# A change to a kernel

A Trainium2 kernel in raw Bass. Each change is traced through the code before it is run; then its result is given, and at the end why.

## The inputs

From the reference program:

~~~python
kernel_name = 'mk_hybrid_d1_jaxref_r4_1f7057'
~~~

The reference program's inputs, by name, type and shape:

~~~text
L0_attn_a_x: float32 [16, 512, 256]
L0_attn_a_Wq: float32 [256, 256]
L0_attn_a_bq: float32 [256]
L0_attn_a_Wk: float32 [256, 256]
L0_attn_a_bk: float32 [256]
L0_attn_a_Wv: float32 [256, 256]
L0_attn_a_bv: float32 [256]
L0_attn_a_Wo: float32 [256, 256]
L0_attn_a_bo: float32 [256]
L0_attn_b_Wqkv: float32 [256, 768]
L0_attn_b_Wo: float32 [256, 256]
L0_ffn_g_info: float32 [12, 2, 256]
L0_ffn_W_qkv: float32 [256, 768]
L0_ffn_W_proj: float32 [256, 256]
L0_ffn_b_proj: float32 [256]
~~~

## The kernel

This version passes the check below. Parts that the changes do not touch are left out, as marked.

~~~python
from contextlib import ExitStack
import concourse.bass as bass
from concourse import mybir
F32 = mybir.dt.float32
BF16 = mybir.dt.bfloat16
ALU = mybir.AluOpType
ACT = mybir.ActivationFunctionType
AX = mybir.AxisListType
P = 128
NB = 16
L = 512
D = 256
H = 16
DH = D // H
T = L // P
KT = D // P
G = 4
NG = H // G
# ... lines 19 to 21 left out
PARTS = 6 * DH
# ... lines 23 to 26 left out
AHEAD = 6
BIG = float(2.0 ** 100)
CAUSAL, SPLIT, ROTARY = "causal", "split", "rotary"
STAGES = [CAUSAL, SPLIT, ROTARY, SPLIT]
Q_BLOCKS = [0, 0, 0, 1, 1, 2]
# ... lines 32 to 53 stand in the diff
def chunks_of(slot):
    g, c, pair = slot // G, slot % G // 2, slot % 2
    return [(G * g + 2 * pair + i, c) for i in range(2)]
def values_of(slot):
    n = slot - 2
    return (0, n // T, n % T) if n >= 0 else (-1, NG - 1, T + n)
def turns_of(kind, b, slot, place=None):
    first, second = TURNS.get(slot, ([], []))
    turns = first + second if place is None else (first, second)[place]
    return [t for t in turns if b + t[1] < NB and (t[0] not in ("ex", "xo") or kind == SPLIT)]
def max_head(b, slot):
    h = slot + AHEAD
# ... lines 66 to 71 left out
class Batch:
# ... lines 73 to 78 left out
    def one(self):
        return bass.ds(self.index(), 1)
# ... lines 81 to 85 left out
def wait_before(eng, sem, b, base, still=None):
    if not isinstance(b, int) or b + base:
        wait_reg(eng, sem, b + base, still)
def wait_reg(eng, sem, value, still=None):
    eng.wait_ge(sem, value)
    if still is not None and not isinstance(value, int):
        eng.sem_inc(still, 1)
class Count:
    def __init__(self, sem, labels, step=1):
        self.sem, self.step = sem, step
        self.at = {lab: (i + 1) * step for i, lab in enumerate(labels)}
        assert len(self.at) == len(labels)
    def after(self, B, *label):
        lab = lambda n: (B.s, n) + label
        if B.turn is None:
            return self.at[lab(B.n)]
        second = self.at[lab(B.n + 2)]
        d = self.at[lab(B.n + 4)] - second
        c = second - d
        assert c > 0 and all(self.at.get(lab(B.n + 2 * i), c) == c + d * i for i in range(LOOPS))
        return B.turn * d + c
    def wait(self, eng, B, *label, still=None):
        if B.turn is None and B.n < 0:
            return
        wait_reg(eng, self.sem, self.after(B, *label), still)
    def wait_earlier(self, eng, B, back, *label):
        v = self.after(B, *label) - self.step * back
        if B.turn is None and v <= 0:
            return
        eng.wait_ge(self.sem, v)
    def position(self, B, *label):
        return self.at[(B.s, B.n) + label] // self.step - 1
def steps_of(per_body, first=None, last=None):
    out = []
    for s, kind in enumerate(STAGES):
        if first:
            out += [(s, 0) + lab for lab in first(kind)]
        for b in range(NB):
            out += [(s, b + off) + lab for off, lab in per_body(kind, b)]
        if last:
            out += [(s, NB - 1) + lab for lab in last(kind)]
    return out
def hybrid_blocks(nc, x_in, w, consts, out):
    ctx = ExitStack()
    with ctx:
        def sb(name, shape, dt=F32):
            return ctx.enter_context(nc.sbuf_tensor(name, shape, dt))
        def ps(name, shape):
            return ctx.enter_context(nc.psum_tensor(name, shape, F32))
        def sem(name):
            return ctx.enter_context(nc.semaphore(name))
        xs = [x_in] + [nc.dram_tensor(f"x_after_{s}", (NB, L, D), F32, kind="Internal").ap() for s in range(3)] + [out]
# ... lines 138 to 151 left out
        cos_t = sb("cos_t", [P, L])
        sin_t = sb("sin_t", [P, L])
        ident = sb("ident", [P, P])
# ... lines 155 to 159 left out
        reg_big = sb("reg_big", [P, NB * T])
        x_new = sb("x_new", [P, T, D])
        bn = sb("bn", [P, T, 6])
        mean_var = sb("mean_var", [P, T, 2])
        var_eps = sb("var_eps", [P, T])
        rstd = sb("rstd", [P, T])
# ... lines 166 to 173 stand in the diff
        qx = [sb(f"qx{i}", [P, H, XW], BF16) for i in range(2)]
        values = [sb(f"values{i}", [P, T, H, VW]) for i in range(2)]
        neg_max = sb("neg_max", [P, G, T])
        shift_parts = sb("shift_parts", [P, 2, G * T], BF16)
# ... lines 178 to 187 stand in the diff
        x_half = sb("x_half", [P, G])
        x_out = sb("x_out", [P, G, DH])
        att = [sb(f"att{i}", [P, T, D]) for i in range(2)]
        att_t = sb("att_t", [P, KT, L])
        x_res = sb("x_res", [P, T, D])
# ... lines 193 to 208 left out
        turn_ps = ps("turn_ps", [P, L])
# ... lines 210 to 215 left out
        turn_full = Count(sem("turn_full"), steps_of(*turn_args))
        turn_free = Count(sem("turn_free"), steps_of(*turn_args))
# ... lines 218 to 227 left out
        sm_full = Count(sem("scores_full"), steps_of(*max_args))
        max_done = Count(sem("max_done"), steps_of(*max_args))
# ... lines 230 to 232 left out
        st_full = Count(sem("scores_t_full"), steps_of(*chunks))
        exp_done = Count(sem("exp_done"), steps_of(*chunks))
        pv_done = Count(sem("pv_done"), steps_of(*tiles))
        o_taken = Count(sem("o_taken"), steps_of(*groups))
        o_inv = Count(sem("o_inv"), steps_of(*groups))
# ... lines 238 to 240 left out
        shift_high = Count(sem("shift_high"), steps_of(*shift_args))
        shift_ready = Count(sem("shift_ready"), steps_of(*shift_args))
        shift_in = Count(sem("shift_in"), steps_of(*shift_args), 16)
        nexts = (lambda kind, b: [(1, ())] if b + 1 < NB else [], lambda kind: [()])
        x_loaded = Count(sem("x_loaded"), steps_of(*nexts), 16)
        bn_done = Count(sem("bn_done"), steps_of(*nexts))
        stats_done = Count(sem("stats_done"), steps_of(*nexts))
        eps_done = Count(sem("eps_done"), steps_of(*nexts))
        rstd_done = Count(sem("rstd_done"), steps_of(*nexts))
        xn_done = Count(sem("xn_done"), steps_of(*nexts))
        qx_done = Count(sem("qx_done"), steps_of(*nexts))
        def of_next(items):
# ... lines 253 to 261 stand in the diff
        stored = Count(sem("stored"), steps_of(lambda kind, b: [(-1, ())], None, lambda kind: [()]), 16)
        xmax_exp = Count(sem("extra_exp"), steps_of(lambda kind, b: [(0, (g,)) for g in range(NG)] if kind == SPLIT else []))
        extra_steps = Count(sem("extra_steps"), steps_of(
            lambda kind, b: [(0, (g, i)) for g in range(NG) for i in range(3)] if kind == SPLIT else []))
        consts_in = sem("consts_in")
# ... lines 267 to 276 left out
        still = sem("passed")
        block = ctx.enter_context(nc.Block())
        def run_stage(eng, s, first, body, finish):
            first(Batch(s, 0))
            body(Batch(s, 0))
            with eng.Fori(0, LOOPS, 1) as i:
                body(Batch(s, 1, i))
                body(Batch(s, 2, i))
            body(Batch(s, NB - 1))
            finish(Batch(s, NB - 1))
        def stage_start(eng, s):
            if s:
                eng.wait_ge(stored.sem, 16 * (NB + 1) * s)
# ... lines 290 to 296 stand in the diff
                   for k in (CAUSAL, SPLIT, ROTARY)}
        loads += weights[CAUSAL] + weights[SPLIT]
        loads.append((wq_class[:, :, :], w["wq_class"].rearrange("(k p) n -> p k n", p=P)))
        for tile, name in ((qk_bias, "qk_bias"), (v_bias, "v_bias"), (o_bias[CAUSAL], "o_bias_causal"),
                           (o_bias[SPLIT], "o_bias_split"), (guide, "guide")):
            loads.append((tile[:, :], w[name]))
        for tile, name in ((cos_t, "cos"), (sin_t, "sin"), (ident, "ident"), (ident_b, "ident_b"),
# ... lines 304 to 310 left out
        def _(sp):
            for dst, src in loads:
                sp.dma_start(dst, src).then_inc(consts_in, 16)
            stage_start(sp, 0)
            def load_x(B):
                xn_done.wait(sp, B + (-1), still=still)
                sp.dma_start(x_new[:, :, :],
                             xs[B.s][B.one()].rearrange("a (t p) d -> p (a t) d", p=P)).then_inc(x_loaded.sem, 16)
            def load_stack(B, q):
# ... lines 320 to 332 stand in the diff
                        qx_done.wait(sp, B + (-2), still=still)
                rows = SHIFT if kind == SPLIT else PARTS
                for g in range(NG):
                    if B.n:
                        sm_full.wait(sp, B + (-1), G * g, 0, still=still)
                    sp.dma_start(tile[B.n % 2][0:rows, G * g:G * (g + 1), :],
                                 dram[B.one(), 0:rows, G * g:G * (g + 1)].rearrange("a r h t -> (a r) h t")).then_inc(here[g].sem, 16)
            def load_residual(B):
# ... lines 341 to 350 stand in the diff
                load_stack(B, False)
            def body(B):
                nxt = B.n + 1 < NB
                if nxt:
# ... lines 355 to 371 stand in the diff
                    stage_start(sp, s)
                if s == 1:
                    for dst, src in weights[ROTARY]:
                        sp.dma_start(dst, src).then_inc(rotary_in, 16)
                if kind == SPLIT:
                    base = NB * n_class
                    def class_batch(b, base=base):
                        wait_before(sp, c_xn, b, base, still)
                        sp.dma_start(x_new[:, :, :],
                                     xs[s][bass.ds(b, 1)].rearrange("a (t p) d -> p (a t) d", p=P)).then_inc(c_x, 16)
                    over_batches(sp, class_batch)
                    sp.wait_ge(c_rtc, n_class + 1)
                    sp.dma_start(mask_d.rearrange("k (b t) -> (k b) t", t=P).rearrange("(a c) t -> c a t", a=2),
                                 class_t[:, :, :]).then_inc(c_dram, 16)
                    sp.wait_ge(c_dram, 16 * (n_class + 1))
                    n = 0
                    for r in range(4):
                        dram = q_stack_d if r < 2 else k_stack_d
                        for h in range(H):
                            sp.dma_start(dram[:, MASK + r % 2, h, :],
                                         mask_d[r].rearrange("(b t) -> b t", b=NB)).then_inc(c_masks, 16)
                            n += 1
                    n_class += 1
                    sp.wait_ge(c_masks, 16 * n * n_class)
                run_stage(sp, s, first, body, finish)
            sp.wait_ge(stored.sem, 16 * (NB + 1) * len(STAGES))
        @block.gpsimd
        def _(pool):
            for i in range(2):
                nc.gpsimd.memset(values[i][:, :, :, DH:DH + 1], 1.0).then_inc(preset, 1)
# ... lines 402 to 457 stand in the diff
                if kind == ROTARY:
                    pool.sem_inc(res_biased.sem, 1)
                else:
                    nc.gpsimd.tensor_tensor(x_res[:, :, :], x_res[:, :, :],
# ... lines 462 to 479 stand in the diff
                    stage_start(pool, s)
                if kind == SPLIT:
                    base = NB * n_class
                    if n_class == 0:
                        pool.wait_ge(g_step, 2)
                        nc.gpsimd.tensor_tensor(norms[:, 0:H], norms[:, H:2 * H], minus_half[:, 0:H], ALU.pow).then_inc(g_step, 1)
                    def class_batch(b, base=base):
                        wait_reg(pool, c_stats, b + (base + 1), still)
                        nc.gpsimd.tensor_scalar(var_eps[:, :], mean_var[:, :, 1], EPS, None, ALU.add).then_inc(c_eps, 1)
                        wait_reg(pool, c_eps, b + (base + 1), still)
                        nc.gpsimd.tensor_tensor(rstd[:, :], var_eps[:, :], minus_half[:, 0:T], ALU.pow).then_inc(c_rstd, 1)
                        wait_reg(pool, c_rstd, b + (base + 1), still)
                        wait_before(pool, c_tr, b, base, still)
                        for t in range(T):
                            last = nc.gpsimd.tensor_scalar(xn[:, t, :], x_new[:, t, :], mean_var[:, t, 0:1],
                                                           rstd[:, t:t + 1], ALU.subtract, ALU.mult)
                        last.then_inc(c_xn, 1)
                        wait_reg(pool, c_norm, b + (base + 1), still)
                        nc.gpsimd.tensor_tensor(cosines[:, :], norms[:, :], minus_half[:, :], ALU.pow).then_inc(c_inv, 1)
                    over_batches(pool, class_batch)
# ... lines 500 to 507 stand in the diff
                nc.vector.memset(q_stack[i][PARTS:ROWS, :, :], 0.0).then_inc(preset, 1)
                nc.vector.memset(k_stack[i][PARTS:ROWS, :, :], 1.0).then_inc(preset, 1)
                nc.vector.memset(qx[i][0:QX_ROWS, :, :], 0.0).then_inc(preset, 1)
            nc.vector.memset(sm[0][:, :], 0.0).then_inc(preset, 1)
            nc.vector.memset(sm[1][:, :], 0.0).then_inc(preset, 1)
            stage_start(dve, 0)
            def statistics(B):
                x_loaded.wait(dve, B)
                for t in range(T):
                    last = nc.vector.bn_stats(bn[:, t, :], x_new[:, t, :])
                last.then_inc(bn_done.sem, 1)
                if B.n:
                    xn_done.wait(dve, B + (-1))
                bn_done.wait(dve, B, still=still)
# ... lines 522 to 527 stand in the diff
                        q_in[g].wait(dve, B)
                    if B.n >= 2 or B.turn is not None:
                        sm_full.wait(dve, B + (-2), "extra", NG - 1)
                    nc.vector.tensor_copy(qx[B.n % 2][0:PARTS, :, 0:8],
                                          q_stack[B.n % 2][0:PARTS, :, 0:8]).then_inc(qx_done.sem, 1)
                else:
                    dve.sem_inc(qx_done.sem, 1)
            def maximum(B, h, t):
                kind = STAGES[B.s]
                if h % G == 0 and t == 0 and (h or B.n):
                    shift_ready.wait(dve, B + (0 if h else -1), (h // G - 1) % NG)
                sm_full.wait(dve, B, h, t)
                n = (t + 1) * P if kind == CAUSAL else L
                bank = sm[sm_full.position(B, h, t) % 2]
                nc.vector.tensor_reduce(neg_max[:, h % G, t:t + 1], bank[:, 0:n], AX.X, ALU.max,
                                        negate=True).then_inc(max_done.sem, 1)
            def shift(B, g):
                max_done.wait(dve, B, G * g + G - 1, T - 1)
                if g or B.n:
                    turn_full.wait(dve, B + (0 if g else -1), "sh", (g - 1) % NG)
# ... lines 548 to 550 left out
                nc.vector.tensor_tensor(shift_parts[:, 1, :], nm, shift_parts[:, 0, :],
                                        ALU.subtract).then_inc(shift_ready.sem, 1)
            def extra_max(B, g):
                sm_full.wait(dve, B, "extra", g)
                if g or B.n:
                    xmax_exp.wait(dve, B + (0 if g else -1), (g - 1) % NG)
                bank = sm[sm_full.position(B, "extra", g) % 2]
                nc.vector.tensor_reduce(x_neg_max[:, :], bank[:, :], AX.X, ALU.max, negate=True).then_inc(max_done.sem, 1)
            def scale_output(B, g):
                turn_full.wait(dve, B, "og", g)
                if g or B.n:
                    turn_free.wait(dve, B + (0 if g else -1), "og", (g - 1) % NG)
                nc.vector.reciprocal(inv_sum[:, :], turn_heads[:, :, DH]).then_inc(o_inv.sem, 1)
                if B.n >= 2 or B.turn is not None:
                    turn_full.wait(dve, B + (-2), "ot", 1)
                o_inv.wait(dve, B, g)
                nc.vector.tensor_tensor(
                    att[B.n % 2][:, :, G * DH * g:G * DH * (g + 1)].rearrange("p t (h c) -> p t h c", h=G),
                    turn_heads[:, :, 0:DH].rearrange("p (t h) c -> p t h c", t=T),
                    inv_sum[:, :].rearrange("p (t h) -> p t h", t=T).unsqueeze(3).broadcast_to([P, T, G, DH]),
                    ALU.mult).then_inc(turn_free.sem, 1)
# ... lines 572 to 579 stand in the diff
                extra_steps.wait(dve, B, g, 1)
                nc.vector.tensor_tensor(x_out[0:REG, :, :], turn_heads[0:REG, 0:G, 0:DH],
                                        x_half[0:REG, :].unsqueeze(2).broadcast_to([REG, G, DH]), ALU.mult).then_inc(extra_steps.sem, 1)
                extra_steps.wait(dve, B, g, 2)
                reg = att[B.n % 2][0:REG, 0, G * DH * g:G * DH * (g + 1)]
                nc.vector.scalar_tensor_tensor(out=reg, in0=reg, scalar=0.5,
                                               in1=x_out[0:REG, :, :].rearrange("p h c -> p (h c)"),
                                               op0=ALU.mult, op1=ALU.add).then_inc(turn_free.sem, 1)
            def take_turn(B, k, i):
                kind = STAGES[B.s]
                if B.turn is None and B.n < 0:
                    turn_full.wait_earlier(dve, B, 0, k, i)
                    dve.sem_inc(turn_free.sem, 1)
                elif k == "v" and kind == CAUSAL:
                    turn_full.wait(dve, B, k, i)
                    if B.n >= 2 or B.turn is not None:
                        pv_done.wait(dve, B + (-2), NG - 1, T - 1)
                    for t in range(2):
                        last = nc.vector.tensor_tensor(
# ... lines 599 to 601 left out
                    last.then_inc(turn_free.sem, 1)
                elif k == "sh":
                    turn_full.wait(dve, B, k, i)
                    if i or B.n:
                        shift_in.wait(dve, B + (0 if i else -1), (i - 1) % NG)
                    nc.vector.tensor_copy(shift_rows[:, :], turn_b[0:2 * G * T, :]).then_inc(turn_free.sem, 1)
                elif k == "og":
                    scale_output(B, i)
                elif k == "xo":
                    mean_of_classes(B, i)
                elif k == "out":
                    turn_full.wait(dve, B, k, i)
                    res_biased.wait(dve, B)
                    half = x_res[:, 2 * i:2 * i + 2, :].rearrange("p t d -> p (t d)")
# ... lines 616 to 621 stand in the diff
                for h in range(AHEAD):
                    for t in range(T):
                        maximum(B, h, t)
                    if h == G - 1:
                        shift(B, 0)
                take_turn(B, "sh", 0)
                register_queries(B)
            def body(B):
# ... lines 630 to 635 stand in the diff
                        if m:
                            maximum(B + m[0], m[1], 2 * place)
                            maximum(B + m[0], m[1], 2 * place + 1)
# ... lines 639 to 650 stand in the diff
                for k, i in finish_turns(STAGES[B.s]):
                    take_turn(B, k, i)
            n_class = 0
            n_clear = 0
            for s, kind in enumerate(STAGES):
                if s:
                    stage_start(dve, s)
                if kind == ROTARY:
                    for i in range(2):
                        nc.vector.memset(q_stack[i][MASK:MASK + 2, :, :], 0.0).then_inc(masks_cleared, 1)
                if kind == SPLIT:
                    base = NB * n_class
                    if n_class == 0:
                        nc.vector.tensor_tensor(prod[:, 0, :], guide[:, :], guide[:, :], ALU.mult).then_inc(g_step, 1)
                        dve.wait_ge(g_step, 1)
                        nc.vector.tensor_reduce(norms[:, H:2 * H], prod[:, 0, :].rearrange("p (h c) -> p h c", h=H),
                                                AX.X, ALU.add).then_inc(g_step, 1)
                        dve.wait_ge(g_step, 3)
                        nc.vector.tensor_tensor(guide[:, :].rearrange("p (h c) -> p h c", h=H),
                                                guide[:, :].rearrange("p (h c) -> p h c", h=H),
                                                norms[:, 0:H].unsqueeze(2).broadcast_to([P, H, DH]), ALU.mult).then_inc(g_step, 1)
                        dve.wait_ge(g_step, 4)
                    def class_batch(b, base=base):
# ... lines 674 to 678 left out
                        wait_reg(dve, c_bn, b + (base + 1), still)
# ... lines 680 to 683 left out
                        for t in range(T):
                            last = nc.vector.tensor_tensor(prod[:, t, :], st[0][:, D * t:D * (t + 1)], guide[:, :], ALU.mult)
                        last.then_inc(c_prod, 1)
                        dve.wait_ge(c_prod, b + (base + 1))
                        nc.vector.tensor_reduce(dots[:, :], prod.rearrange("p t (h c) -> p (t h) c", h=H),
                                                AX.X, ALU.add).then_inc(c_dots, 1)
                        dve.wait_ge(c_sq, b + (base + 1))
                        nc.vector.tensor_reduce(norms[:, :], square.rearrange("p t (h c) -> p (t h) c", h=H),
                                                AX.X, ALU.add).then_inc(c_norm, 1)
                        dve.wait_ge(c_inv, b + (base + 1))
                        nc.vector.tensor_tensor(dots[:, :], dots[:, :], cosines[:, :], ALU.mult).then_inc(c_cos, 1)
                        dve.wait_ge(c_cos, b + (base + 1))
                        nc.vector.tensor_reduce(sim_b[:, :], dots[:, :].rearrange("p (t h) -> p t h", h=H),
                                                AX.X, ALU.add).then_inc(c_simb, 1)
                        dve.wait_ge(c_simb, b + (base + 1))
                        nc.vector.tensor_scalar(sim[:, bass.ds(b * T, T)], sim_b[:, :], 1.0 / H, None, ALU.mult).then_inc(c_sim, 1)
# ... lines 700 to 706 left out
                    dve.wait_ge(c_sim, NB * (n_class + 1))
# ... lines 708 to 726 left out
                    dve.sem_inc(c_rows, 1)
# ... lines 728 to 733 left out
        def _(act):
            stage_start(act, 0)
            nc.scalar.mul(q_bias[:, :], qk_bias[:, 0:KT], DH ** -0.5).then_inc(masks_cleared, 1)
            def exponential(B, h, c, i):
# ... lines 738 to 740 left out
                if h % G == 0 and (g or B.n):
                    pv_done.wait(act, B + (0 if g else -1), (g - 1) % NG, 2 * c + 1)
                n = chunk_offset(kind, 2 * c + 1) + L - key_start(kind, 2 * c + 1)
                nc.scalar.activation(probs[c][:, h % G, 0:n], st[i][:, 0:n], ACT.Exp).then_inc(exp_done.sem, 1)
            def take_sums(B, g):
                pv_done.wait(act, B, g, T - 1)
                if g or B.n:
                    turn_full.wait(act, B + (0 if g else -1), "og", (g - 1) % NG)
                nc.scalar.copy(out_sums[:, :], o_ps[:, :]).then_inc(o_taken.sem, 1)
            def extra_exp(B, g):
                max_done.wait(act, B, "extra", g)
# ... lines 752 to 758 stand in the diff
                              shift_rows[:, :]).then_inc(shift_in.sem, 16)
            def take_turn(B, k, i):
                kind = STAGES[B.s]
                if B.turn is None and B.n < 0:
                    return
                if k == "xt":
                    turn_full.wait(act, B, k, i)
# ... lines 766 to 780 stand in the diff
                        pv_done.wait(act, B + (-2), NG - 1, T - 1)
                    for t in range(2):
                        last = nc.scalar.copy(values[B.n % 2][:, 2 * i + t, :, 0:DH],
                                              turn_ps[:, D * t:D * (t + 1)].rearrange("p (h c) -> p h c", h=H))
                    last.then_inc(turn_free.sem, 1)
                elif k == "ot":
                    turn_full.wait(act, B, k, i)
                    nc.scalar.copy(att_t[:, i, :], turn_ps[:, :]).then_inc(turn_free.sem, 1)
                elif k == "ex":
# ... lines 790 to 796 stand in the diff
                for k, i in PREPARE:
                    take_turn(B, k, i)
                shift_dma(B, 0)
            def body(B):
                kind = STAGES[B.s]
                for slot in range(H):
                    if kind == SPLIT and slot % G == 2:
                        extra_exp(B, slot // G)
                    off, g, kt = values_of(slot)
                    for place, (h, c) in enumerate(chunks_of(slot)):
                        exponential(B, h, c, place)
                        if place and kt == T - 1 and B.n + off >= 0:
# ... lines 809 to 814 stand in the diff
                                    shift_dma(B + o, i)
            def finish(B):
# ... lines 817 to 822 stand in the diff
                    stage_start(act, s)
                if kind == SPLIT:
                    base = NB * n_class
                    def class_batch(b, base=base):
                        act.wait_ge(c_tr, b + (base + 1))
                        nc.scalar.copy(xn_t[:, :, :].rearrange("p k t -> p (k t)"), st[1][:, :]).then_inc(c_trc, 1)
# ... lines 829 to 835 left out
        def _(pe):
# ... lines 837 to 839 left out
            def max_tiles(B, h, tiles, slot_in_group):
# ... lines 841 to 846 left out
                for t in tiles:
                    max_done.wait_earlier(pe, B, 2, h, t)
                    if t == 1 and slot_in_group is not None:
                        xmax_exp.wait(pe, *slot_in_group)
                    n = (t + 1) * P if kind == CAUSAL else L
                    bank = sm[sm_full.position(B, h, t) % 2]
# ... lines 853 to 858 left out
            def extra_tile(B, g):
                qx_done.wait(pe, B)
                max_done.wait_earlier(pe, B, 2, "extra", g)
                bank = sm[sm_full.position(B, "extra", g) % 2]
# ... lines 863 to 884 left out
            def output_sums(B, g, kt):
                kind = STAGES[B.s]
                exp_done.wait(pe, B, G * g + G - 1, kt // 2)
                if g == 0 and kt == 0:
                    turn_free.wait(pe, B, "v", 1)
                if kt == 0 and (g or B.n):
                    o_taken.wait(pe, B + (0 if g else -1), (g - 1) % NG)
# ... lines 892 to 896 left out
            def turn(B, k, i):
                kind = STAGES[B.s]
                if B.turn is None and B.n < 0:
                    turn_free.wait_earlier(pe, B, 1, k, i)
                    pe.sem_inc(turn_full.sem, 1)
                    return
                if k == "xt":
                    xn_done.wait(pe, B)
                elif k == "sh":
                    shift_ready.wait(pe, B, i)
                elif k == "ex":
                    xmax_exp.wait(pe, B, i)
                elif k == "og":
                    o_taken.wait(pe, B, i)
                turn_free.wait_earlier(pe, B, 1, k, i)
# ... lines 912 to 914 left out
                elif k == "qk":
                    weight = (wq if i < 2 else wk)[kind]
                    m = i % 2
                    for kt in range(KT):
                        last = nc.tensor.matmul(turn_ps[:, :], weight[:, kt, m * P:(m + 1) * P], xn_t[:, kt, :],
                                                start=kt == 0, stop=kt == KT - 1)
                elif k == "v":
                    for j in range(2):
                        t = 2 * i + j
                        for kt in range(KT):
                            last = nc.tensor.matmul(turn_ps[:, j * D:(j + 1) * D], xn_t[:, kt, t * P:(t + 1) * P],
                                                    wv[kind][:, kt, :], start=kt == 0, stop=kt == KT - 1)
                elif k == "sh":
                    last = nc.tensor.transpose(turn_b[0:2 * G * T, :],
# ... lines 929 to 935 stand in the diff
                elif k == "xo":
                    for h in range(G):
                        for kt in range(T):
                            last = nc.tensor.matmul(turn_heads[0:8, h, :], x_probs_t[:, kt, XW * h:XW * h + 8],
                                                    values[B.n % 2][:, kt, G * i + h, :], start=kt == 0, stop=kt == T - 1)
                elif k == "ot":
                    for t in range(T):
                        last = nc.tensor.transpose(turn_ps[:, t * P:(t + 1) * P], att[B.n % 2][:, t, i * P:(i + 1) * P], ident[:, :])
# ... lines 944 to 949 left out
                last.then_inc(turn_full.sem, 1)
            def first(B):
# ... lines 952 to 956 left out
            def body(B):
# ... lines 958 to 987 left out
            for s, kind in enumerate(STAGES):
                if s:
                    stage_start(pe, s)
                if kind == ROTARY:
                    pe.wait_ge(rotary_in, 16 * len(weights[ROTARY]))
# ... lines 993 to 1017 left out
def kernel(**inputs):
# ... lines 1019 to 1030 left out
    for kind, q, k, v, o in (
        (CAUSAL, a["L0_attn_a_Wq"].T, a["L0_attn_a_Wk"].T, a["L0_attn_a_Wv"].T, a["L0_attn_a_Wo"].T),
        (SPLIT, *np.split(a["L0_ffn_W_qkv"], 3, axis=1), a["L0_ffn_W_proj"]),
        (ROTARY, *np.split(a["L0_attn_b_Wqkv"], 3, axis=1), a["L0_attn_b_Wo"]),
    ):
# ... lines 1036 to 1058 left out
    def put(name, value):
        value = np.ascontiguousarray(value)
        arrays[name] = value
        return nc.dram_tensor(name, value.shape, mybir.dt.from_np(value.dtype), kind="ExternalInput").ap()
# ... lines 1063 to 1069 left out
~~~

## The check

Each version is built for the chip and then run in the instruction-level simulator with its race detector on. The run must end, and the outputs must be finite and agree with the reference within bounds. A version can fail by a data race, a semaphore race, a deadlock, NaN or inf, wrong values, a read of memory that it has not written, or a refusal by the build. The simulator fills memory that was never written with NaN and refuses most reads of bytes that still belong to an earlier tile.

## Change 1, to the kernel above

~~~diff
--- before.py
+++ after.py
@@ -32,22 +32,24 @@
 K_BLOCKS = [0, 1, 2, 0, 1, 0]
 TURNS = {
     1: ([("xt", 1, 0)], [("xt", 1, 1)]),
-    2: ([("sh", 0, 1)], [("qk", 1, 0)]),
-    3: ([("qk", 1, 1)], [("og", -1, 3)]),
-    4: ([("qk", 1, 2)], [("qk", 1, 3)]),
+    2: ([("qk", 1, 2)], [("sh", 0, 1)]),
+    3: ([("qk", 1, 3)], [("qk", 1, 0)]),
+    4: ([("qk", 1, 1)], [("og", -1, 3)]),
     5: ([("xo", -1, 3)], [("ex", 0, 0)]),
-    6: ([("sh", 0, 2)], [("og", 0, 0)]),
+    6: ([("og", 0, 0)], [("sh", 0, 2)]),
     7: ([("xo", 0, 0)], [("ex", 0, 1)]),
     8: ([("v", 1, 0)], [("v", 1, 1)]),
     9: ([("ot", -1, 0)], [("ot", -1, 1)]),
-    10: ([("sh", 0, 3)], [("og", 0, 1)]),
+    10: ([("og", 0, 1)], [("sh", 0, 3)]),
     11: ([("xo", 0, 1)], [("ex", 0, 2)]),
     12: ([("out", -1, 0)], []),
     13: ([("out", -1, 1)], []),
-    14: ([("sh", 1, 0)], [("og", 0, 2)]),
+    14: ([("og", 0, 2)], [("sh", 1, 0)]),
     15: ([("xo", 0, 2)], [("ex", 0, 3)]),
 }
-PREPARE = [("xt", 0), ("xt", 1), ("qk", 0), ("qk", 1), ("qk", 2), ("qk", 3), ("v", 0), ("v", 1)]
+PREPARE = [("xt", 0), ("xt", 1), ("qk", 2), ("qk", 3), ("qk", 0), ("qk", 1), ("v", 0), ("v", 1)]
+NORMALISE_AT, ROTATE_AT, SPLIT_AT = (0, 0), (4, 1), (5, 0)
+STORE_AT = 14
 def finish_turns(kind):
     return ([("og", 3)] + ([("xo", 3)] if kind == SPLIT else [])
             + [("ot", 0), ("ot", 1), ("out", 0), ("out", 1)])
@@ -166,8 +168,8 @@
         xn = sb("xn", [P, T, D])
         xn_t = sb("xn_t", [P, KT, L])
         qk_f = sb("qk_f", [P, 4, L])
-        rot_f = sb("rot_f", [P, KT, L])
-        rest = sb("rest", [P, L])
+        sines = {"k": sb("k_sines", [P, 2, L])}
+        rest = {"q": sb("rest_q", [P, 2, L]), "k": sines["k"]}
         parts = sb("parts", [P, 4, 3, L], BF16)
         q_stack = [sb(f"q_stack{i}", [P, H, L], BF16) for i in range(2)]
         k_stack = [sb(f"k_stack{i}", [P, H, L], BF16) for i in range(2)]
@@ -178,10 +180,10 @@
         shift_rows = sb("shift_rows", [2 * G * T, P], BF16)
         probs = [sb(f"probs{i}", [P, G, 2 * L]) for i in range(2)]
         x_neg_max = sb("x_neg_max", [P, 1])
-        x_probs = sb("x_probs", [P, L])
-        x_probs_t = sb("x_probs_t", [P, T, P])
-        rot_a = x_probs[:, :]
-        rot_b = x_probs_t[:, :, :].rearrange("p t c -> p (t c)")
+        x_probs_both = sb("x_probs_both", [P, 2, L])
+        x_probs = x_probs_both[:, 0, :]
+        x_probs_t = x_probs_both[:, 1, :].rearrange("p (t c) -> p t c", t=T)
+        sines["q"] = x_probs_both
         out_sums = sb("out_sums", [P, L])
         inv_sum = sb("inv_sum", [P, T * G])
         x_inv = sb("x_inv", [P, G])
@@ -253,9 +255,9 @@
             return (lambda kind, b: [(1, i) for i in items] if b + 1 < NB else [], lambda kind: list(items))
         q_in = [Count(sem(f"q_in{g}"), steps_of(*nexts), 16) for g in range(NG)]
         k_in = [Count(sem(f"k_in{g}"), steps_of(*nexts), 16) for g in range(NG)]
-        split_steps = Count(sem("split_steps"), steps_of(*of_next([(j, i) for j in range(4) for i in range(4)])))
-        rot_steps = Count(sem("rot_steps"), steps_of(*of_next([(j, i) for j in range(4) for i in range(3)])))
-        parts_out = Count(sem("parts_out"), steps_of(*of_next([(j, i) for j in range(4) for i in range(6)])), 16)
+        prep = {side: Count(sem(f"prep_{side}"), steps_of(*of_next([(i,) for i in range(6)]))) for side in "qk"}
+        parts_out = {side: Count(sem(f"parts_out_{side}"), steps_of(*of_next([(j, i) for j in range(2) for i in range(6)])), 16)
+                     for side in "qk"}
         prevs = (lambda kind, b: [(-1, ())] if b else [], None, lambda kind: [()])
         res_loaded = Count(sem("res_loaded"), steps_of(*prevs), 16)
         res_biased = Count(sem("res_biased"), steps_of(*prevs))
@@ -290,7 +292,37 @@
             else:
                 eng.wait_ge(consts_in, 16 * len(loads))
                 eng.wait_ge(preset, PRESETS)
-        nothing = lambda B: None
+        def rotate(eng, ops, B, side, still=None):
+            if STAGES[B.s] != ROTARY:
+                eng.sem_inc(prep[side].sem, 3)
+                return
+            a = 0 if side == "q" else 2
+            x, sin_x = qk_f[:, a:a + 2, :], sines[side]
+            both = lambda t: t[:, :].unsqueeze(1).broadcast_to([P, 2, L])
+            turn_free.wait(eng, B, "qk", a + 1, still=still)
+            ops.tensor_tensor(sin_x[:, :, :], x, both(sin_t), ALU.mult).then_inc(prep[side].sem, 1)
+            prep[side].wait(eng, B, 0, still=still)
+            ops.tensor_tensor(x, x, both(cos_t), ALU.mult).then_inc(prep[side].sem, 1)
+            prep[side].wait(eng, B, 1, still=still)
+            ops.tensor_tensor(x[:, 0, :], x[:, 0, :], sin_x[:, 1, :], ALU.subtract)
+            ops.tensor_tensor(x[:, 1, :], x[:, 1, :], sin_x[:, 0, :], ALU.add).then_inc(prep[side].sem, 1)
+        def split(eng, ops, B, side, still=None):
+            a = 0 if side == "q" else 2
+            x = qk_f[:, a:a + 2, :]
+            high, middle, low = (parts[:, a:a + 2, i, :] for i in range(3))
+            if B.n:
+                parts_out[side].wait(eng, B + (-1), 1, 5, still=still)
+            if STAGES[B.s] == ROTARY:
+                prep[side].wait(eng, B, 2, still=still)
+                ops.tensor_copy(high, x).then_inc(prep[side].sem, 1)
+                prep[side].wait(eng, B, 3, still=still)
+            else:
+                turn_free.wait(eng, B, "qk", a + 1, still=still)
+                eng.sem_inc(prep[side].sem, 1)
+            ops.tensor_tensor(middle, x, high, ALU.subtract)
+            ops.tensor_tensor(rest[side][:, :, :], x, high, ALU.subtract).then_inc(prep[side].sem, 1)
+            prep[side].wait(eng, B, 4, still=still)
+            ops.tensor_tensor(low, rest[side][:, :, :], middle, ALU.subtract).then_inc(prep[side].sem, 1)
         loads = []
         weights = {k: [(tile[k][:, :, :], w[f"{name}_{k}"].rearrange("(k p) n -> p k n", p=P))
                        for tile, name in ((wq, "wq"), (wk, "wk"), (wv, "wv"), (wo, "wo"))]
@@ -320,13 +352,14 @@
                 kind = STAGES[B.s]
                 tile, dram, blocks, here = ((q_stack, q_stack_d, Q_BLOCKS, q_in) if q
                                             else (k_stack, k_stack_d, K_BLOCKS, k_in))
-                for j in ((0, 1) if q else (2, 3)):
-                    split_steps.wait(sp, B, j, 3, still=still)
+                side = "q" if q else "k"
+                prep[side].wait(sp, B, 5, still=still)
+                for j in range(2):
                     for i, part in enumerate(blocks):
-                        row = DH * i + 8 * (j % 2)
+                        row = DH * i + 8 * j
                         sp.dma_start(dram[B.one(), row:row + 8].rearrange("a r h t -> (a r h) t"),
-                                     parts[:, j, part, :]).then_inc(parts_out.sem, 16)
-                parts_out.wait(sp, B, 1 if q else 3, 5, still=still)
+                                     parts[:, j + (0 if q else 2), part, :]).then_inc(parts_out[side].sem, 16)
+                parts_out[side].wait(sp, B, 1, 5, still=still)
                 if B.n >= 2 or B.turn is not None:
                     st_full.wait(sp, B + (-2), H - 1, 1, still=still)
                     if q:
@@ -341,10 +374,6 @@
                 stored.wait(sp, B + (-1), still=still)
                 sp.dma_start(x_res[:, :, :],
                              xs[B.s][B.one()].rearrange("a (t p) d -> p (a t) d", p=P)).then_inc(res_loaded.sem, 16)
-            def store(B):
-                turn_free.wait(sp, B, "out", 1, still=still)
-                sp.dma_start(xs[B.s + 1][B.one()].rearrange("a (t p) d -> p (a t) d", p=P),
-                             x_res[:, :, :]).then_inc(stored.sem, 16)
             def first(B):
                 load_x(B)
                 load_stack(B, True)
@@ -355,17 +384,11 @@
                     load_x(B + 1)
                 if B.n:
                     load_residual(B + (-1))
-                else:
-                    sp.sem_inc(stored.sem, 16)
                 if nxt:
                     load_stack(B + 1, True)
-                if nxt:
                     load_stack(B + 1, False)
-                if B.n:
-                    store(B + (-1))
             def finish(B):
                 load_residual(B)
-                store(B)
             n_class = 0
             for s, kind in enumerate(STAGES):
                 if s:
@@ -402,56 +425,11 @@
                 nc.gpsimd.memset(values[i][:, :, :, DH + 1:VW], 0.0).then_inc(preset, 1)
             nc.gpsimd.memset(minus_half[:, :], -0.5).then_inc(preset, 1)
             stage_start(pool, 0)
-            def normalise(B):
+            def deviation(B):
                 stats_done.wait(pool, B, still=still)
                 nc.gpsimd.tensor_scalar(var_eps[:, :], mean_var[:, :, 1], EPS, None, ALU.add).then_inc(eps_done.sem, 1)
                 eps_done.wait(pool, B, still=still)
                 nc.gpsimd.tensor_tensor(rstd[:, :], var_eps[:, :], minus_half[:, 0:T], ALU.pow).then_inc(rstd_done.sem, 1)
-                rstd_done.wait(pool, B, still=still)
-                if B.n:
-                    turn_full.wait(pool, B + (-1), "xt", 1, still=still)
-                for t in range(T):
-                    last = nc.gpsimd.tensor_scalar(xn[:, t, :], x_new[:, t, :], mean_var[:, t, 0:1],
-                                                   rstd[:, t:t + 1], ALU.subtract, ALU.mult)
-                last.then_inc(xn_done.sem, 1)
-            def rotate(B, q):
-                a, b = (0, 1) if q else (2, 3)
-                turn_free.wait(pool, B, "qk", b, still=still)
-                if q:
-                    if B.n:
-                        split_steps.wait(pool, B + (-1), 3, 3, still=still)
-                else:
-                    split_steps.wait(pool, B, 1, 3, still=still)
-                for j, (own, other, op) in enumerate(((a, b, ALU.subtract), (b, a, ALU.add))):
-                    if j:
-                        rot_steps.wait(pool, B, a, 2, still=still)
-                    nc.gpsimd.tensor_tensor(rot_a, qk_f[:, own, :], cos_t[:, :], ALU.mult).then_inc(rot_steps.sem, 1)
-                    nc.gpsimd.tensor_tensor(rot_b, qk_f[:, other, :], sin_t[:, :], ALU.mult).then_inc(rot_steps.sem, 1)
-                    rot_steps.wait(pool, B, a + j, 1, still=still)
-                    nc.gpsimd.tensor_tensor(rot_f[:, j, :], rot_a, rot_b, op).then_inc(rot_steps.sem, 1)
-            def split(B, j, src):
-                if B.n:
-                    parts_out.wait(pool, B + (-1), j, 5, still=still)
-                nc.gpsimd.tensor_copy(parts[:, j, 0, :], src).then_inc(split_steps.sem, 1)
-                split_steps.wait(pool, B, j, 0, still=still)
-                nc.gpsimd.tensor_tensor(rest[:, :], src, parts[:, j, 0, :], ALU.subtract).then_inc(split_steps.sem, 1)
-                split_steps.wait(pool, B, j, 1, still=still)
-                nc.gpsimd.tensor_copy(parts[:, j, 1, :], rest[:, :]).then_inc(split_steps.sem, 1)
-                split_steps.wait(pool, B, j, 2, still=still)
-                nc.gpsimd.tensor_tensor(parts[:, j, 2, :], rest[:, :], parts[:, j, 1, :], ALU.subtract).then_inc(split_steps.sem, 1)
-            def splits(B, q):
-                rotary = STAGES[B.s] == ROTARY
-                if rotary:
-                    rotate(B, q)
-                for m in range(2):
-                    j = m + (0 if q else 2)
-                    if rotary:
-                        rot_steps.wait(pool, B, j, 2, still=still)
-                        split(B, j, rot_f[:, m, :])
-                    else:
-                        turn_free.wait(pool, B, "qk", j, still=still)
-                        split(B, j, qk_f[:, j, :])
-                        pool.sem_inc(rot_steps.sem, 3)
             def bias_residual(B):
                 res_loaded.wait(pool, B, still=still)
                 kind = STAGES[B.s]
@@ -462,18 +440,16 @@
                                             o_bias[kind][:, :].unsqueeze(1).broadcast_to([P, T, D]),
                                             ALU.add).then_inc(res_biased.sem, 1)
             def first(B):
-                normalise(B)
-                splits(B, True)
-                splits(B, False)
+                deviation(B)
+                rotate(pool, nc.gpsimd, B, "k", still)
+                split(pool, nc.gpsimd, B, "k", still)
             def body(B):
-                nxt = B.n + 1 < NB
-                if nxt:
-                    normalise(B + 1)
+                if B.n + 1 < NB:
+                    deviation(B + 1)
+                    rotate(pool, nc.gpsimd, B + 1, "k", still)
+                    split(pool, nc.gpsimd, B + 1, "k", still)
                 if B.n:
                     bias_residual(B + (-1))
-                if nxt:
-                    splits(B + 1, True)
-                    splits(B + 1, False)
             n_class = 0
             for s, kind in enumerate(STAGES):
                 if s:
@@ -500,8 +476,7 @@
                     pool.wait_ge(c_ext, n_class + 1)
                     nc.gpsimd.partition_all_reduce(all_extremes[:, :], extremes[:, :], P, bass.bass_isa.ReduceOp.max).then_inc(c_all, 1)
                     n_class += 1
-                run_stage(pool, s, first, body,
-                          lambda B: bias_residual(B))
+                run_stage(pool, s, first, body, bias_residual)
         @block.vector
         def _(dve):
             for i in range(2):
@@ -522,6 +497,14 @@
                 for t in range(T):
                     last = nc.vector.bn_aggr(mean_var[:, t, :], bn[:, t, :])
                 last.then_inc(stats_done.sem, 1)
+            def normalise(B):
+                rstd_done.wait(dve, B)
+                if B.n:
+                    turn_full.wait(dve, B + (-1), "xt", 1)
+                for t in range(T):
+                    last = nc.vector.tensor_scalar(xn[:, t, :], x_new[:, t, :], mean_var[:, t, 0:1],
+                                                   rstd[:, t:t + 1], ALU.subtract, ALU.mult)
+                last.then_inc(xn_done.sem, 1)
             def register_queries(B):
                 if STAGES[B.s] == SPLIT:
                     for g in range(NG):
@@ -572,8 +555,6 @@
             def mean_of_classes(B, g):
                 turn_full.wait(dve, B, "xo", g)
                 turn_free.wait(dve, B, "og", g)
-                if g or B.n:
-                    turn_free.wait(dve, B + (0 if g else -1), "xo", (g - 1) % NG)
                 nc.vector.reciprocal(x_inv[0:REG, :], turn_heads[0:REG, 0:G, DH]).then_inc(extra_steps.sem, 1)
                 extra_steps.wait(dve, B, g, 0)
                 nc.vector.tensor_scalar(x_half[0:REG, :], x_inv[0:REG, :], 0.5, None, ALU.mult).then_inc(extra_steps.sem, 1)
@@ -616,6 +597,9 @@
                     nc.vector.tensor_tensor(half, turn_ps[:, :], half, ALU.add).then_inc(turn_free.sem, 1)
             def first(B):
                 statistics(B)
+                normalise(B)
+                rotate(dve, nc.vector, B, "q")
+                split(dve, nc.vector, B, "q")
                 if STAGES[B.s] == CAUSAL:
                     take_turn(B, "v", 0)
                     take_turn(B, "v", 1)
@@ -630,6 +614,14 @@
                 kind = STAGES[B.s]
                 if B.n + 1 < NB:
                     statistics(B + 1)
+                def prepare(slot, place):
+                    if B.n + 1 < NB:
+                        if (slot, place) == NORMALISE_AT:
+                            normalise(B + 1)
+                        if (slot, place) == ROTATE_AT:
+                            rotate(dve, nc.vector, B + 1, "q")
+                        if (slot, place) == SPLIT_AT:
+                            split(dve, nc.vector, B + 1, "q")
                 for slot in range(H):
                     m = max_head(B.n, slot)
                     for place in range(2):
@@ -639,12 +631,14 @@
                         if place == 0:
                             for k, off, i in turns_of(kind, B.n, slot, 0):
                                 take_turn(B + off, k, i)
+                            prepare(slot, 0)
                     if kind == SPLIT and slot % G == 1:
                         extra_max(B, slot // G)
                     if m and m[1] % G == G - 1:
                         shift(B + m[0], m[1] // G)
                     for k, off, i in turns_of(kind, B.n, slot, 1):
                         take_turn(B + off, k, i)
+                    prepare(slot, 1)
                 if B.n + 1 < NB:
                     register_queries(B + 1)
             def finish(B):
@@ -752,7 +746,7 @@
                 if g or B.n:
                     turn_full.wait(act, B + (0 if g else -1), "ex", (g - 1) % NG)
                 bank = sm[sm_full.position(B, "extra", g) % 2]
-                nc.scalar.activation(x_probs[:, :], bank[:, :], ACT.Exp, bias=x_neg_max[:, :]).then_inc(xmax_exp.sem, 1)
+                nc.scalar.activation(x_probs, bank[:, :], ACT.Exp, bias=x_neg_max[:, :]).then_inc(xmax_exp.sem, 1)
             def shift_dma(B, g):
                 turn_free.wait(act, B, "sh", g)
                 act.dma_start(q_stack[B.n % 2][SHIFT:SHIFT + 2, G * g:G * g + G, :],
@@ -766,15 +760,21 @@
                     nc.scalar.copy(xn_t[:, i, :], turn_ps[:, :]).then_inc(turn_free.sem, 1)
                 elif k == "qk":
                     turn_full.wait(act, B, k, i)
+                    side = "q" if i < 2 else "k"
                     if B.n:
-                        split_steps.wait(act, B + (-1), 3 if i > 1 else 1, 3)
+                        prep[side].wait(act, B + (-1), 5)
+                        if kind != ROTARY:
+                            parts_out[side].wait(act, B + (-1), 1, 5)
                     scale = DH ** -0.5 if i < 2 else 1.0
                     if kind == CAUSAL:
                         bias = q_bias[:, i:i + 1] if i < 2 else qk_bias[:, i:i + 1]
-                        nc.scalar.activation(qk_f[:, i, :], turn_ps[:, :], ACT.Identity, bias=bias,
-                                             scale=scale).then_inc(turn_free.sem, 1)
+                        project = lambda dst: nc.scalar.activation(dst, turn_ps[:, :], ACT.Identity, bias=bias, scale=scale)
                     else:
-                        nc.scalar.activation(qk_f[:, i, :], turn_ps[:, :], ACT.Copy, scale=scale).then_inc(turn_free.sem, 1)
+                        project = lambda dst: nc.scalar.activation(dst, turn_ps[:, :], ACT.Copy, scale=scale)
+                    last = project(qk_f[:, i, :])
+                    if kind != ROTARY:
+                        last = project(parts[:, i, 0, :])
+                    last.then_inc(turn_free.sem, 1)
                 elif k == "v" and kind != CAUSAL:
                     turn_full.wait(act, B, k, i)
                     if B.n >= 2 or B.turn is not None:
@@ -790,7 +790,11 @@
                     turn_full.wait(act, B, k, i)
                     if i or B.n:
                         turn_full.wait(act, B + (0 if i else -1), "xo", (i - 1) % NG)
-                    nc.scalar.copy(x_probs_t[:, :, :].rearrange("p t c -> p (t c)"), turn_ps[:, :]).then_inc(turn_free.sem, 1)
+                    nc.scalar.copy(x_probs_both[:, 1, :], turn_ps[:, :]).then_inc(turn_free.sem, 1)
+            def store(B):
+                turn_free.wait(act, B, "out", 1)
+                act.dma_start(xs[B.s + 1][B.one()].rearrange("a (t p) d -> p (a t) d", p=P),
+                              x_res[:, :, :]).then_inc(stored.sem, 16)
             def first(B):
                 if B.s == 0:
                     act.wait_ge(masks_cleared, 1)
@@ -809,6 +813,11 @@
                             take_sums(B + off, g)
                         for k, o, i in turns_of(kind, B.n, slot, place):
                             take_turn(B + o, k, i)
+                        if place and slot == STORE_AT:
+                            if B.n:
+                                store(B + (-1))
+                            else:
+                                act.sem_inc(stored.sem, 16)
                         if place:
                             for k, o, i in turns_of(kind, B.n, slot, 0):
                                 if k == "sh":
@@ -817,6 +826,7 @@
                 take_sums(B, NG - 1)
                 for k, i in finish_turns(STAGES[B.s]):
                     take_turn(B, k, i)
+                store(B)
             n_class = 0
             for s, kind in enumerate(STAGES):
                 if s:
@@ -929,7 +939,7 @@
                                                shift_parts[:, :, :].rearrange("p a c -> p (a c)"), ident_b[:, :])
                 elif k == "ex":
                     for t in range(T):
-                        last = nc.tensor.transpose(turn_ps[:, t * P:(t + 1) * P], x_probs[:, t * P:(t + 1) * P], ident[:, :])
+                        last = nc.tensor.transpose(turn_ps[:, t * P:(t + 1) * P], x_probs_both[:, 0, t * P:(t + 1) * P], ident[:, :])
                 elif k == "og":
                     for t in range(T):
                         last = nc.tensor.transpose(turn_ps[:, t * P:(t + 1) * P], out_sums[:, t * P:(t + 1) * P], ident[:, :])
~~~

### Trace

1. Hunks in order.
- TURNS/PREPARE: the k projections ("qk" 2, 3) come before q; every "sh" entry moves from the first list of its slot to the second (slots 2, 6, 10, 14); new constants NORMALISE_AT, ROTATE_AT, SPLIT_AT and STORE_AT.
- Buffers: rot_f goes; rest becomes one [P,2,L] per side; sines k is rest k; sines q is x_probs_both, which also holds x_probs and x_probs_t.
- Semaphores: split_steps and rot_steps become prep[q], prep[k] with 6 labels; parts_out is per side.
- New rotate and split helpers, q on the Vector engine and k on GpSimd.
- SP: load_stack waits prep 5; store leaves SP.
- GpSimd: deviation, k rotate, k split, then bias_residual.
- Vector: normalise, prepare, one removed "xo" wait.
- ScalarE: "qk" also writes parts[:, i, 0, :]; store at slot 14; x_probs names change. PE "ex" reads x_probs_both[:, 0].

2. prep counts. ROTARY: sine, cosine, last combine, high, rest, low give +1 each, 6 in all. Other stages: `eng.sem_inc(prep[side].sem, 3)`, then 1, then rest and low, again 6. Batch 0 ends at 6, batch 1 at 12, batch 15 at 96 within a stage. Label 5 is therefore the final value of each batch.

3. Can the early `sem_inc` of 3 overtake the previous low increment? On GpSimd, deviation(B+1) waits eps_done, whose instruction follows the low subtract on the same strict FIFO. On the Vector engine, statistics(B+1) waits bn_done for a later instruction. Both put low's completion before the next +3. The question closes there.

4. Rotation arithmetic. The sine product reads x and is waited for (label 0) before `x * cos` overwrites x. Label 1 is waited for before the two combines. They compute x0 cos − x1 sin and x1 cos + x0 sin, on separate halves of x, reading unchanged sin_x. Label 2 rides the later instruction. The operands are SBUF views, those of `cos_t` and `sin_t` with a step-0 middle dimension, and no PSUM is touched, which GpSimd cannot access.

5. parts and rest. Who writes high outside ROTARY? ScalarE's second projection, and turn_free "qk" a+1 rides the last one, which split waits for. Overwriting for the next batch waits `prep[side]` label 5 and `parts_out[side]` (1, 5) of the preceding batch, so both subtractions and the stores to DRAM are done. middle and rest only read high. low waits label 4. This closes.

6. Normalisation. deviation(B+1) overwrites rstd only after stats_done(B+1); bn_aggr for B+1 waits xn_done(B), the reader of rstd. xn is overwritten after turn_full "xt" 1 of the previous batch. load_x still waits xn_done. For batch 0, rstd_done comes from GpSimd's first(), which needs only stats_done. No cycle here.

7. x_probs_both. Its q-sine use is limited to ROTARY; the "ex"/"xo" turns are filtered to SPLIT by turns_of. Stage boundaries wait for stored = 16·17·s, and the last store follows "out" after the last "xo". Stored counts: the fake 16 at B.n = 0, fifteen stores in bodies, one in finish: 17 steps. The removed "xo" wait is covered because turn_free "og" g lies after "xo" g−1 in the turn chain.

8. Now the "sh" move. The consumer on the Vector engine is
`shift_in.wait(dve, B + (0 if i else -1), (i - 1) % NG)` under `if i or B.n`, before shift_rows is rewritten. The producer is shift_dma, whose DMA carries `.then_inc(shift_in.sem, 16)`. Who calls shift_dma after the change? ScalarE's first() calls `shift_dma(B, 0)`. ScalarE's body has
`if place:` / `for k, o, i in turns_of(kind, B.n, slot, 0):` / `if k == "sh":` / `shift_dma(B + o, i)`.
These are context lines, unchanged.

9. Does any "sh" still appear in place 0? turns_of with place 0 returns `(first, second)[0]`, the first list. By slot:
- 2: first = [("qk",1,2)], second = [("sh",0,1)].
- 6: first = [("og",0,0)], second = [("sh",0,2)].
- 10: first = [("og",0,1)], second = [("sh",0,3)].
- 14: first = [("og",0,2)], second = [("sh",1,0)].
No first list holds "sh". The body loop never calls shift_dma. Might take_turn on ScalarE do it? Its branches printed are "xt", "qk", "v", "ot", "ex"; none handles "sh". finish adds none.

10. Run stage 0, batch 0. first(): "sh" 0 is copied to shift_rows and shift_dma(0,0) raises shift_in to 16. Body, slot 2 place 1: the Vector engine takes "sh" 1, waits shift_in for (0,0) = 16, met, and copies rows. Nobody starts the DMA for group 1. Slot 6 place 1: "sh" 2 waits shift_in for (0,1) = 32. The value stays 16 because only shift_dma increments this semaphore among the printed lines, and ScalarE has no call left for it. The Vector engine stops for ever. Group 1's shift rows also never reach q_stack; whether PE waits for them sooner stands in left-out lines, but an earlier wait there would stall too.

11. Could other engines rescue the count? SP's DMAs use q_in, k_in, parts_out and others. Middle and last trips repeat the absence: batch 8 and batch 15 would also issue none. With the Vector engine stopped, turn_free is not raised for "sh" 2, PE's next turn cannot proceed, "out" never comes, and stored never reaches 16·17.

12. Other places before slot 6. rotate at (4,1) needs turn_free "qk" 1, produced at slot 4 place 0. split at (5,0) follows. GpSimd's k split needs "qk" 3 from slot 3, ahead of bias_residual, and "out" needs that bias only at slot 12. These do not block or race.

13. Weighing: the count, rotation, parts and x_probs sharing all close. The missing shift_dma is certain on every schedule and is met in the first batch. Nothing found raises a race before it. The forecast is a hang on shift_in.

Verdict before the run: it deadlocks (chance of passing: 3 in 100).

### Result

The version deadlocked.

~~~text
DeadlockException: Deadlock detected!
simulate(): machine quiescent with 9 timeline(s) still parked — deadlock:
  Core 0: PE waits for ACT, ACT waits for PE.
  The program has branches, so an instruction said to be still to come may never run.
  Core 0: PE is stuck at I-11964 (EventSemaphore, just before kernel.py:889): shift_in (Sem111) is 16 and must be >= 32. ACT I-9268 (DMACopy, kernel.py:752) would add 16, but comes 348 instructions after I-8583, where ACT is stuck; 2 more instructions would add to it.
  Core 0: ACT is stuck at I-8583 (EventSemaphore, just before kernel.py:738): scores_t_full (Sem104) is 8 and must be >= 9. PE I-11968 (Matmult, kernel.py:892) would add 1, but comes 4 instructions after I-11964, where PE is stuck; 503 more instructions would add to it.
  Core 0: PL is stuck at I-1978 (EventSemaphore, just before kernel.py:430): stats_done (Sem114) is 2 and must be >= 3. DVE I-2841 (BNStatsAggregate, kernel.py:498) would add 1, but comes 102 instructions after I-2654, where DVE is stuck; 13 more instructions would add to it.
  Core 0: DVE is stuck at I-2654 (TensorReduce, kernel.py:525): scores_full (Sem102) is 40 and must be >= 41. PE I-11971 (Matmult, kernel.py:866) would add 1, but comes 6 instructions after I-11964, where PE is stuck; 1015 more instructions would add to it.
  Core 0: SP is stuck at I-
~~~

## Trying a fix

Steps 8 to 10 found it. PE holds at `shift_in` 16, needing 32, because the ScalarE body scans only the first list for "sh"; ACT, stuck on `scores_t_full` 8 of 9, follows. The repair must scan both lists, at the slot's end.

~~~diff
--- before.py
+++ after.py
@@ -820,5 +820,5 @@
                                 act.sem_inc(stored.sem, 16)
                         if place:
-                            for k, o, i in turns_of(kind, B.n, slot, 0):
+                            for k, o, i in turns_of(kind, B.n, slot):
                                 if k == "sh":
                                     shift_dma(B + o, i)
~~~

With no place given, `turns_of` joins both lists, so slots 2, 6, 10 and 14 each issue one `shift_dma`, and `shift_in` again gains four steps a batch. ScalarE now waits at the slot's end for the Vector engine's second-place turn; that needs no later exponential in the printed lines. The likely remaining risks are PE's order in left-out lines and a race that the hang hid. Chance of passing: 85 in 100.

The patched version passed the check.

The run confirms that the hang is gone under the check; the patched version was not run on a chip. The patch cures the fault and keeps the new TURNS. "must scan both lists" is too strong: no first list holds "sh", so the second alone would do. "each issue one" fails in the last batch, whose slot 14 issues none. The stated risk about PE guessed at left-out lines. As in the unchanged kernel, ScalarE's next exponential waits for the Vector engine's "sh" copy, which is now a second-place turn of the slot.

## Why change 1 failed

A wait can be met only by increments whose issue does not itself depend on that wait being passed. In the unchanged kernel "sh" stood in the first list, so the loop that asks for place 0 found it and started each group's DMA, apart from the first group of a stage, which `first` starts.

A chip would hang too; the Trainium skill's page on debugging hangs names unsatisfiable waits as a cause (not run).

The trace in hindsight. The forecast of a hang was right. Steps 8 and 9 decided it.

Step 10 is false in "The Vector engine stops for ever" at slot 6 on shift_in: by the message it stops earlier, at a maximum needing scores_full 41 (likely in slot 4), and PE is the engine waiting for 32. Its "ScalarE has no call left for it" is false: three `first` calls of later stages remain, unreachable. Step 11's "With the Vector engine stopped, turn_free is not raised for "sh" 2" gives the wrong chain; PE stops first.

Step 10 left open whether PE waits sooner, resting on left-out lines; the message settles that it does. The patched version's pass bears out step 13's view that the rest closes, as far as the check reaches.

To carry over. When a schedule entry changes list or place, look up every consumer that selects it by place, and for each wait count the increments its helper still issues that do not lie behind that wait.
